# A change to a kernel

A Trainium2 kernel in Tile. Each change is traced through the code before it is run; then its result is given, and at the end why.

## The reference

~~~python
import numpy as np
import jax
import jax.numpy as jnp
def _softmax(x, axis=-1):
    return jax.nn.softmax(x, axis=axis)
def _gelu(x):
    return jax.nn.gelu(x, approximate=True)
def _silu(x):
    return jax.nn.silu(x)
def _sigmoid(x):
    return jax.nn.sigmoid(x)
def _layernorm(x, axis=-1, eps=1e-5):
    m = jnp.mean(x, axis=axis, keepdims=True)
    v = jnp.var(x, axis=axis, keepdims=True)
    return (x - m) / jnp.sqrt(v + eps)
def _scatter_add(tgt, idx, src, axis=0):
    return tgt.at[idx].add(src)
def _segment_sum(src, seg, n):
    return jax.ops.segment_sum(src, seg, n)
kernel_name = 'mk_adj_seq_d1_adj_256_870abe'
def setup_inputs(seed: int = 0):
    np.random.seed(seed)
    _w = jnp.asarray
    def _rec_inputs():
        import jax
        import jax.numpy as jnp
        _gk = jax.random.key(seed)
        x = -9.806e-05 + 1 * jax.random.normal(jax.random.fold_in(_gk, 1), (16, 1024, 256), jnp.float32)
        _a = jax.random.bernoulli(jax.random.fold_in(_gk, 2), 0.00390625, (1024, 1024))
        _a = jnp.logical_or(_a, jnp.swapaxes(_a, -1, -2))
        _a = jnp.logical_or(_a, jnp.eye(1024, dtype=bool))
        _af = _a.astype(jnp.float32)
        _af = _af * jax.random.uniform(jax.random.fold_in(_gk, 3), (1024, 1024), jnp.float32, 0.05, 0.189921)
        adj = _af
        return x, adj
    x, adj = _rec_inputs()
    def _L0_gnn_setup():
        import jax, jax.numpy as jnp
        import numpy as np
        B, C, D = (16, 128, 256)
        key = jax.random.key(seed)
        ks = jax.random.split(key, 12)
        s = 0.05
        return {'h_t': jax.random.normal(ks[0], (B, C, D), jnp.float32), 'A_a': jax.random.normal(ks[1], (C, C), jnp.float32) * s, 'A_m': jax.random.normal(ks[2], (C, C), jnp.float32) * s, 'W1': jax.random.normal(ks[3], (2 * D, D), jnp.float32) * s, 'b1': jax.random.normal(ks[4], (D,), jnp.float32) * s, 'W2': jax.random.normal(ks[5], (D, 1), jnp.float32) * s, 'b2': jax.random.normal(ks[6], (1,), jnp.float32) * s, 'Wa': jax.random.normal(ks[7], (D, D), jnp.float32) * s, 'ba': jax.random.normal(ks[8], (D,), jnp.float32) * s, 'Wm': jax.random.normal(ks[9], (D, D), jnp.float32) * s, 'bm': jax.random.normal(ks[10], (D,), jnp.float32) * s, 'beta1': jnp.float32(1.0), 'beta2': jnp.float32(1.0), 'beta3': jnp.float32(1.0)}
    _L0_gnn_all = _L0_gnn_setup()
    _L0_gnn_in = {k: v for k, v in _L0_gnn_all.items() if k in ('W1', 'b1', 'W2', 'b2', 'Wa', 'ba', 'Wm', 'bm', 'beta1', 'beta2', 'beta3', )}
    del _L0_gnn_all
    return {
        "x": x,
        "adj": adj,
        "L0_gnn_W1": _L0_gnn_in["W1"],
        "L0_gnn_b1": _L0_gnn_in["b1"],
        "L0_gnn_W2": _L0_gnn_in["W2"],
        "L0_gnn_b2": _L0_gnn_in["b2"],
        "L0_gnn_Wa": _L0_gnn_in["Wa"],
        "L0_gnn_ba": _L0_gnn_in["ba"],
        "L0_gnn_Wm": _L0_gnn_in["Wm"],
        "L0_gnn_bm": _L0_gnn_in["bm"],
        "L0_gnn_beta1": _L0_gnn_in["beta1"],
        "L0_gnn_beta2": _L0_gnn_in["beta2"],
        "L0_gnn_beta3": _L0_gnn_in["beta3"],
    }
def reference(x, adj, L0_gnn_W1, L0_gnn_b1, L0_gnn_W2, L0_gnn_b2, L0_gnn_Wa, L0_gnn_ba, L0_gnn_Wm, L0_gnn_bm, L0_gnn_beta1, L0_gnn_beta2, L0_gnn_beta3):
    import jax
    import jax.numpy as jnp
    def _L0_gnn_ref(h_t, A_a, A_m, W1, b1, W2, b2, Wa, ba, Wm, bm, beta1, beta2, beta3):
        import jax, jax.numpy as jnp
        import numpy as np
        B, C, D = (16, 128, 256)
        d = h_t.shape[-1]
        pre_u = jnp.einsum('bud,dk->buk', h_t, W1[:d])
        pre_v = jnp.einsum('bvd,dk->bvk', h_t, W1[d:])
        hidden = jax.nn.relu(pre_u[:, :, None, :] + pre_v[:, None, :, :] + b1)
        S = jax.nn.sigmoid(jnp.einsum('buvk,ko->buvo', hidden, W2)[..., 0] + b2[0])
        a_t = jnp.einsum('buv,bud->bvd', S * A_a, h_t)
        m_t = jnp.einsum('uv,bud->bvd', A_m, h_t) * h_t
        z_t = beta1 * h_t + beta2 * (jnp.einsum('bvd,de->bve', a_t, Wa) + ba) + beta3 * (jnp.einsum('bvd,de->bve', m_t, Wm) + bm)
        return z_t
    x = _L0_gnn_ref(x, adj, adj, L0_gnn_W1, L0_gnn_b1, L0_gnn_W2, L0_gnn_b2, L0_gnn_Wa, L0_gnn_ba, L0_gnn_Wm, L0_gnn_bm, L0_gnn_beta1, L0_gnn_beta2, L0_gnn_beta3)
    return x
~~~

## The kernel

This version passes the check below.

~~~python
from contextlib import ExitStack
import concourse.bass as bass
import concourse.tile as tile
from concourse import bass_isa, mybir
from concourse._compat import with_exitstack
FP = mybir.dt.float32
FR = mybir.dt.float32r
I32 = mybir.dt.int32
AF = mybir.ActivationFunctionType
ALU = mybir.AluOpType
AX = mybir.AxisListType
P = 128
@with_exitstack
def kernel_body(
    ctx: ExitStack,
    tc: tile.TileContext,
    x: bass.AP,
    xT: bass.AP,
    adj: bass.AP,
    adjT: bass.AP,
    W1: bass.AP,
    b1: bass.AP,
    W2: bass.AP,
    b2: bass.AP,
    Wa: bass.AP,
    ba: bass.AP,
    Wm: bass.AP,
    bm: bass.AP,
    beta1: bass.AP,
    beta2: bass.AP,
    beta3: bass.AP,
    out: bass.AP,
):
    nc = tc.nc
    B, N, D = x.shape
    NT = N // P
    DC = D // P
    GB = 4
    NG = B // GB
    GD = GB * D
    W = 64
    NW = P // W
    TW = 5
    E = TW * P
    S = 24
    U = W // 2
    Q = 4
    V = W // Q
    QUARTERS = [[0], [0, 1], [1, 2], [2, 3], [3]]
    RC = 5 + S
    BIG = float(N * N)
    assert D == 256 and DC == 2 and NW == 2 and S % 8 == 0 and TW == Q + 1
    const = ctx.enter_context(tc.tile_pool(name="const", bufs=1))
    dram = ctx.enter_context(tc.tile_pool(name="dram", bufs=1, space=bass.MemoryType.DRAM))
    table = [dram.tile([N, 2 * GD], FP, name=f"table{g}") for g in range(NG)]
    adj_flat = adjT.rearrange("v (u one) -> (v u) one", one=1)
    x_rows = x.rearrange("b n d -> n b d")
    xT_rows = xT.rearrange("b (c p) n -> p (b c) n", p=P)
    def load_rows(src, n, name, engine=nc.scalar, at_=None):
        t = const.tile([P, n], FP, name=name) if at_ is None else at_
        engine.dma_start(t, bass.AP(tensor=src.tensor, offset=src.offset, ap=[[0, P], [1, n]]))
        return t
    def load_weights(src, name, engine=nc.scalar):
        t = const.tile([P, DC, D], FP, name=name)
        engine.dma_start(t, src.rearrange("(c p) k -> p c k", p=P))
        return t
    w_u = load_weights(W1[0:D], "w_u")
    def fixed(shape, name, dt=FP):
        return const.tile(shape, dt, name=name)
    ones = fixed([P, 2], "ones")
    nc.vector.memset(ones[:, 0:1], 1.0)
    nc.vector.memset(ones[:, 1:2], -1.0)
    nc.scalar.activation(fixed([P, 2], "gated"), ones, AF.Sigmoid)
    ukey = fixed([P, N], "ukey")
    nc.vector.tensor_tensor_scan(ukey, ones[:, 0:1].to_broadcast([P, N]), ones[:, 1:2].to_broadcast([P, N]),
                                 float(N + 1), ALU.mult, ALU.add)
    upto = fixed([P, E], "upto")
    nc.vector.tensor_scalar(upto, ukey[:, :E], -1.0, float(N), ALU.mult, ALU.add)
    rows32 = fixed([P, 32], "rows32")
    nc.vector.transpose(rows32, upto[:, :32])
    row = rows32[:, 0:1]
    for q in range(1, P // 32):
        sl = slice(32 * q, 32 * q + 32)
        nc.vector.tensor_scalar(row[sl], row[sl], float(32 * q), None, ALU.add)
    late = fixed([P, 1], "late")
    nc.vector.tensor_scalar(late, row, float(W), None, ALU.is_ge)
    soon = fixed([P, 1], "soon")
    nc.vector.tensor_scalar(soon, row, float(W), None, ALU.is_lt)
    MID = TW // 2
    inw = fixed([P, 1], "inw")
    nc.vector.scalar_tensor_tensor(inw, late, -float(W), row, ALU.mult, ALU.add)
    from_q = fixed([P, NW * Q + 1], "from_q")
    nc.vector.tensor_scalar(from_q, upto[:, :NW * Q + 1], float(V), row, ALU.mult, ALU.is_le)
    hv = fixed([P, NW, Q, 1], "hv")
    nc.vector.tensor_tensor(hv.rearrange("p w q one -> p (w q one)"), from_q[:, :-1], from_q[:, 1:], ALU.subtract)
    mine = fixed([P, Q], "mine")
    nc.vector.tensor_tensor(mine, hv[:, 0, :, 0], hv[:, 1, :, 0], ALU.add)
    upper = fixed([P, 1], "upper")
    nc.vector.tensor_scalar(upper, inw, float(U), None, ALU.is_ge)
    since = fixed([P, 1], "since")
    nc.vector.scalar_tensor_tensor(since, upper, 2.0, mine[:, 1:2], ALU.mult, ALU.add)
    nc.vector.tensor_tensor(since, since, mine[:, 3:4], ALU.add)
    nc.vector.tensor_scalar(since, since, float(P), None, ALU.mult)
    until = fixed([P, 1], "until")
    nc.vector.tensor_scalar(until, since, float(2 * P), None, ALU.add)
    base = fixed([P, 1], "base")
    nc.vector.tensor_scalar(base, upper, float(E), None, ALU.mult)
    low_ = fixed([P, 1], "low_")
    nc.vector.tensor_scalar(low_, mine[:, 1:2], float(P), None, ALU.mult)
    second_ = fixed([P, 1], "second_")
    nc.vector.tensor_scalar(second_, mine[:, 2:3], float(P), None, ALU.mult)
    high_ = fixed([P, 1], "high_")
    nc.vector.tensor_scalar(high_, second_, -1.0, float(E), ALU.mult, ALU.add)
    sums = fixed([P, 4, NW, Q, V], "sums")
    ahead = sums[:, 0].rearrange("p w q v -> p (w q) v")
    same = hv.rearrange("p w q one -> p (w q) one").to_broadcast([P, NW * Q, V])
    nc.vector.memset(sums[:, 1:], 0.0)
    nc.vector.tensor_scalar(ahead, upto[:, :P].rearrange("p (q v) -> p q v", v=V), row, None, ALU.is_gt)
    nc.vector.tensor_tensor(ahead, ahead, same, ALU.mult)
    def of(q, n=1):
        return hv[:, :, q:q + n, :].to_broadcast([P, NW, n, V])
    nc.vector.tensor_tensor(sums[:, 0, :, 2:, :], sums[:, 0, :, 2:, :], of(2, 2), ALU.subtract)
    nc.vector.tensor_copy(sums[:, 1, :, 1:2, :], of(0))
    nc.vector.tensor_scalar(sums[:, 1, :, 2:3, :], of(3), -1.0, None, ALU.mult)
    nc.vector.tensor_copy(sums[:, 2, :, 2:3, :], of(1))
    nc.vector.tensor_tensor(sums[:, 3, :, 2:3, :], of(0), of(1), ALU.add)
    slot_of = fixed([P, NW, TW], "slot_of")
    for w in range(NW):
        nc.vector.tensor_scalar(slot_of[:, w, :], upto[:, :TW], float(P), row, ALU.mult, ALU.add)
    ident = fixed([P, P], "ident")
    nc.vector.tensor_scalar(ident, upto[:, :P], row, None, ALU.is_equal)
    place = upto[:, :W].rearrange("p (q v) -> p q v", v=V)
    slot, nth = upto, upto[:, :S]
    unit = fixed([P, P], "unit", FR)
    nc.vector.tensor_scalar(unit, upto[:, :P], 0.0, None, ALU.is_ge)
    edge = fixed([P, 1], "edge")
    nc.vector.tensor_scalar(edge, inw, 0.0, None, ALU.is_equal)
    def spread(parts, v):
        nc.vector.tensor_copy(parts, v)
        nc.vector.tensor_tensor(parts[W:], v[W:], parts[W:].bitcast(FP), ALU.subtract)
        nc.vector.tensor_scalar(parts, parts.bitcast(FP), edge, None, ALU.mult)
    b1_p = fixed([P, D], "b1_p", FR)
    bias_p = fixed([P, D], "bias_p", FR)
    uidx = const.tile([P, NT * NW, TW], I32, name="uidx")
    vidx = const.tile([P, NT * NW, TW], I32, name="vidx")
    val = const.tile([P, NT * NW, TW], FP, name="val")
    onehot = const.tile([P, NT * NW, 2 * Q, V], mybir.dt.bfloat16, name="onehot")
    whose = const.tile([P, NT * NW, E], mybir.dt.uint8, name="whose")
    thr = const.tile([P, NT], FP, name="thr")
    rest = const.tile([P, NT], FP, name="rest")
    nc.gpsimd.memset(val, 0.0)
    turns = const.tile([P, NT + 1], I32, name="turns")
    main = ctx.enter_context(ExitStack())
    gat = main.enter_context(tc.tile_pool(name="gat", bufs=1))
    one = main.enter_context(tc.tile_pool(name="one", bufs=1))
    big = main.enter_context(tc.tile_pool(name="big", bufs=2))
    hts = main.enter_context(tc.tile_pool(name="hts", bufs=NT + 2))
    hta = main.enter_context(tc.tile_pool(name="hta", bufs=2))
    wk = main.enter_context(tc.tile_pool(name="wk", bufs=3))
    lst = ExitStack()
    lists_done = lst.close
    lst = lst.enter_context(tc.tile_pool(name="lst", bufs=1))
    psc = main.enter_context(tc.tile_pool(name="psc", bufs=2, space=bass.MemoryType.PSUM))
    psa = main.enter_context(tc.tile_pool(name="psa", bufs=1, space=bass.MemoryType.PSUM))
    psm = main.enter_context(tc.tile_pool(name="psm", bufs=2, space=bass.MemoryType.PSUM))
    def small(name):
        return psm.tile([P, 512], FP, name="misc")
    def aside(vt):
        return psc.tile([P, GD], FP, name="pc") if vt < EARLY - 1 else small("pl")
    NF = 7
    at_slot, free = {}, list(range(NF))
    EARLY = 4
    fetched = []
    for i in range(NF):
        fetched.append(gat.tile([P, 2 * GD], FP, name=f"fetched{i}"))
    def lists(vt):
        key = fetched[vt + 1][:, :N] if vt < EARLY else lst.tile([P, N], FP, name="key", bufs=1)
        (nc.sync if vt < EARLY else nc.gpsimd).dma_start(key, adjT[vt * P:(vt + 1) * P, :])
        yield "load"
        R = lst.tile([P, RC], FP, name="R", bufs=4)
        top = R[:, 5:5 + S]
        count = lst.tile([P, 1], FP, name="count", bufs=4)
        unread = whose[:, vt * NW:(vt + 1) * NW, :].rearrange("p w e -> p (w e)")[:, :N]
        for c in range(0, N, N if vt < EARLY else N // 2):
            c = slice(c, c + (N if vt < EARLY else N // 2))
            nc.vector.scalar_tensor_tensor(key[:, c], key[:, c], 0.0, ukey[:, c], ALU.not_equal, ALU.mult)
            yield "op"
        yield "slot"
        nc.scalar.activation(unread, key, AF.Sign, accum_out=count)
        yield "cut"
        cand = lst.tile([P, N // P, 8], FP, name="cand", bufs=2)
        for c in range(N // P):
            nc.vector.max(cand[:, c, :], key[:, c * P:(c + 1) * P])
            if c < N // P - 1:
                yield "op"
        yield "cut"
        cut = lst.tile([P, 1], FP, name="cut", bufs=2)
        nc.vector.tensor_reduce(cut, cand[:, :, 7], AX.X, ALU.max)
        yield "op"
        keys = cand.rearrange("p c e -> p (c e)")
        nc.vector.scalar_tensor_tensor(keys, keys, cut, keys, ALU.is_ge, ALU.mult)
        yield "op"
        for s in range(0, S, 8):
            nc.vector.max(top[:, s:s + 8], keys)
            yield "op"
            if s + 8 < S:
                nc.vector.scalar_tensor_tensor(keys, keys, top[:, s + 7:s + 8], keys, ALU.is_lt, ALU.mult)
                yield "op"
        used = lst.tile([P, S], FP, name="used", bufs=4)
        nc.vector.tensor_scalar(used, top, 0.0, None, ALU.is_gt, ALU.add, accum_out=R[:, 0:1])
        yield "op"
        nc.vector.tensor_scalar(R[:, 2:3], row, float(N), float(vt * P * N), ALU.mult, ALU.add)
        yield "op"
        nc.vector.memset(R[:, 3:4], 1.0)
        yield "op"
        nc.vector.tensor_copy(R[:, 4:5], inw)
        yield "step"
        pw = aside(vt)
        for i in range(4):
            nc.tensor.matmul(pw[:, i:i + 1], sums[:, i].rearrange("p w q v -> p (w q v)"), R[:, 0:1],
                             start=True, stop=True)
        yield "wait"
        first = R[:, 1:2]
        from_ = lst.tile([P, 1], FP, name="from", bufs=4)
        nc.vector.tensor_scalar(from_, pw[:, 1:2], base, low_, ALU.add, ALU.max)
        yield "op"
        nc.vector.scalar_tensor_tensor(first, from_, high_, pw[:, 0:1], ALU.min, ALU.add)
        yield "op"
        nc.vector.tensor_scalar(from_, pw[:, 2:3], second_, since, ALU.add, ALU.max)
        yield "op"
        nc.vector.tensor_tensor(from_, pw[:, 3:4], from_, ALU.max)
        yield "op"
        held = lst.tile([P, 1], FP, name="held", bufs=4)
        nc.vector.tensor_scalar(held, first, -1.0, until, ALU.mult, ALU.add)
        yield "op"
        nc.vector.tensor_scalar(held, held, 0.0, R[:, 0:1], ALU.max, ALU.min)
        yield "op"
        nc.vector.scalar_tensor_tensor(held, first, from_, held, ALU.is_ge, ALU.mult)
        yield "op"
        nc.vector.tensor_tensor(R[:, 0:1], held, first, ALU.add)
        yield "op"
        nc.vector.tensor_tensor(rest[:, vt:vt + 1], count, held, ALU.subtract)
        yield "cut"
        mark = lst.tile([P, E], FP, name="made", bufs=1)
        nc.vector.tensor_scalar(mark, slot, R[:, 0:1], None, ALU.is_lt)
        yield "op"
        none = lst.tile([P, 1], FP, name="none", bufs=4)
        nc.vector.tensor_scalar(none, held, 0.0, float(N + 1), ALU.is_equal, ALU.mult)
        yield "op"
        nc.vector.tensor_scalar(held, held, -1.0, None, ALU.add)
        yield "op"
        nc.vector.scalar_tensor_tensor(mark, slot, first, mark, ALU.is_ge, ALU.mult)
        yield "op"
        last = lst.tile([P, 1], FP, name="last", bufs=4)
        nc.vector.scalar_tensor_tensor(used, nth, held, top, ALU.is_equal, ALU.mult, accum_out=last)
        yield "op"
        nc.vector.tensor_tensor(thr[:, vt:vt + 1], last, none, ALU.add)
        yield "op"
        RR = lst.tile([P, NW, RC], FP, name="RR", bufs=2)
        few = lst.tile([P, E], mybir.dt.uint8, name="few", bufs=2)
        yield "slot"
        for w, mine in enumerate((soon, late)):
            nc.vector.tensor_scalar(RR[:, w, :], R, mine, None, ALU.mult)
        yield "step"
        nc.gpsimd.tensor_copy(few, mark)
        for w in range(NW):
            for h in range(2):
                nc.gpsimd.dma_start(whose[h * W:(h + 1) * W, vt * NW + w, :], few[w * W:(w + 1) * W])
        pe = aside(vt)
        for j in range(TW):
            nc.tensor.matmul(pe[:, j * NW * RC:(j + 1) * NW * RC], mark[:, j * P:(j + 1) * P],
                             RR.rearrange("p w r -> p (w r)"), start=True, stop=True)
        M = NW * TW
        L = lst.tile([P, M, RC], FP, name="L", bufs=2)
        nc.scalar.copy(L.rearrange("p (w j) r -> p w j r", w=NW),
                       pe[:, :M * RC].rearrange("p (j w r) -> p w j r", w=NW, r=RC))
        yield "wait"
        s_of = lst.tile([P, M], FP, name="s_of", bufs=2)
        nc.vector.tensor_tensor(s_of, slot_of.rearrange("p w j -> p (w j)"), L[:, :, 1], ALU.subtract)
        yield "op"
        eq = lst.tile([P, M, S], FP, name="eq", bufs=1)
        nc.vector.tensor_tensor(eq, nth.unsqueeze(1).to_broadcast([P, M, S]),
                                s_of.unsqueeze(2).to_broadcast([P, M, S]), ALU.is_equal)
        yield "op"
        nc.vector.tensor_tensor(eq, eq, L[:, :, 5:], ALU.mult)
        yield "op"
        k_of = lst.tile([P, M], FP, name="k_of", bufs=2)
        nc.vector.tensor_reduce(k_of, eq, AX.X, ALU.add)
        yield "op"
        sl = slice(vt * NW, (vt + 1) * NW)
        nc.vector.tensor_scalar(uidx[:, sl].rearrange("p w j -> p (w j)"), k_of, -1.0, float(N), ALU.mult, ALU.add)
        yield "op"
        nc.vector.tensor_tensor(k_of, L[:, :, 2], k_of, ALU.subtract)
        yield "op"
        nc.vector.scalar_tensor_tensor(k_of, L[:, :, 3], -BIG, k_of, ALU.mult, ALU.add)
        yield "op"
        nc.vector.tensor_scalar(vidx[:, sl].rearrange("p w j -> p (w j)"), k_of, BIG + N, None, ALU.add)
        yield "op"
        wanted.extend((i, j) for i in range(vt * NW, (vt + 1) * NW) for j in range(TW))
        yield "cut"
        col = L.rearrange("p (w j) r -> p w j r", w=NW)
        for i in range(2):
            nc.vector.tensor_tensor(
                onehot[:, sl].rearrange("p w (q i) v -> p w q i v", i=2)[:, :, :, i, :],
                place.unsqueeze(1).to_broadcast([P, NW, Q, V]),
                col[:, :, i:i + Q, 4:5].to_broadcast([P, NW, Q, V]), ALU.is_equal)
            if i == 0:
                yield "op"
    wanted = []
    def fetch_val(n):
        for i, j in wanted[:n]:
            nc.gpsimd.indirect_dma_start(
                out=val[:, i, j:j + 1], out_offset=None, in_=adj_flat,
                in_offset=bass.IndirectOffsetOnAxis(ap=vidx[:, i, j:j + 1], axis=0),
                bounds_check=N * N - 1, oob_is_err=False)
        del wanted[:n]
    longest = const.tile([P, NT], FP, name="longest")
    def count_rest():
        most = const.tile([P, 1], FP, name="most")
        nc.vector.tensor_reduce(most, longest, AX.X, ALU.max)
        nc.vector.tensor_copy(turns[:, :NT], longest)
        nc.vector.tensor_copy(turns[:, NT:], most)
    due = {}
    def after(step, f):
        due.setdefault(step, []).append(f)
    FIRST = 6
    order = [(g, vt) for some in (range(FIRST), range(FIRST, NT)) for g in range(2) for vt in some]
    again = [(g, vt) for g, vt in order if vt >= FIRST]
    order += [(g, vt) for g in range(2, NG) for vt in range(NT)]
    hTs = {}
    aside_ = again + [(NG - 1, 0), (NG - 1, 1)]
    def load_hT(k):
        g, nt = k
        hTs[k] = hta.tile([P, GB, DC, P], FP, name="hT_") if k in aside_ else hts.tile([P, GB, DC, P], FP, name="hT")
        nc.sync.dma_start(hTs[k].rearrange("p b c n -> p (b c) n"),
                          xT_rows[:, g * GB * DC:(g + 1) * GB * DC, nt * P:(nt + 1) * P])
    def copy_h(k, engine=nc.scalar):
        g, nt = k
        engine.dma_start(table[g][nt * P:(nt + 1) * P, GD:].rearrange("n (b d) -> n b d", b=GB),
                            x_rows[nt * P:(nt + 1) * P, g * GB:(g + 1) * GB, :])
    def half_product(p, hT, wt, h, begun):
        for bb in range(2):
            for i in range(DC):
                nc.tensor.matmul(p[:, bb * D:(bb + 1) * D], hT[:, 2 * h + bb, i, :], wt[:, i, :],
                                 start=(i == 0 and not begun), stop=(i == DC - 1), skip_group_check=begun)
    def add_row(p, parts):
        nc.tensor.matmul(p, unit, parts.unsqueeze(1).to_broadcast([P, 2, D]),
                         start=True, stop=False, skip_group_check=True)
    def rows(k, tab=None):
        g, nt = k
        for h in range(2):
            step = yield
            c = slice(2 * h * D, (2 * h + 2) * D)
            p = small("p")
            half_product(p, hTs[k], w_u, h, False)
            t = big.tile([P, 2 * D], FP, name=f"tab{h}", bufs=1) if tab is None else tab[:, c]
            nc.scalar.copy(t, p)
            if h == 1 and k in again:
                del hTs[k]
            if tab is None:
                after(step + 1, lambda t=t, c=c: nc.sync.dma_start(table[g][nt * P:(nt + 1) * P, c], t))
        if tab is not None:
            after(step + 1, lambda: nc.sync.dma_start(table[g][nt * P:(nt + 1) * P, :GD], tab))
    cuts = {}
    def halves(k):
        X = cuts[k] = big.tile([P, NW, GD], FR, name="X")
        low = one.tile([P, GD], FP, name="low")
        for h in range(2):
            step = yield
            c = slice(2 * h * D, (2 * h + 2) * D)
            p = small("p")
            add_row(p, b1_p)
            half_product(p, hTs[order[k]], w_v, h, True)
            nc.scalar.copy(X[:, 0, c], p)
            nc.scalar.copy(low[:, c], p)
        after(step + (2 if k else 1), lambda: nc.vector.tensor_tensor(low, low, X[:, 0, :].bitcast(FP), ALU.subtract))
        yield
        nc.scalar.copy(X[W:, 1, :], X[W:, 0, :].bitcast(FP))
        for w in range(NW):
            yield
            nc.scalar.copy(X[(1 - w) * W:(2 - w) * W, w, :], low[w * W:(w + 1) * W])
    engines = mybir.EngineType
    main.enter_context(tc.manual_schedule(
        engines={engines.PE, engines.DVE, engines.Activation, engines.Pool, engines.SP}))
    def do(step):
        for f in due.pop(step, ()):
            f()
    def go(gen, step):
        try:
            gen.send(step)
        except StopIteration:
            pass
    T = TW * NW
    BS = NG * NT
    def where(n):
        k, s = divmod(n, T)
        w, j = divmod(s, TW)
        return k, *order[k], w, j
    def fetch(n):
        k, g, vt, w, j = where(n)
        at_slot[n] = free.pop(0)
        nc.gpsimd.indirect_dma_start(
            out=fetched[at_slot[n]], out_offset=None, in_=table[g],
            in_offset=bass.IndirectOffsetOnAxis(ap=uidx[:, vt * NW + w, j:j + 1], axis=0),
            bounds_check=N - 1, oob_is_err=False)
    def whole(pieces):
        return (said for said in pieces if said not in ("op", "slot"))
    made = [whole(lists(vt)) if vt < EARLY else lists(vt) for vt in range(NT)]
    turn = [(g, vt) for g in range(2) for vt in (*range(FIRST, NT), *range(FIRST))]
    tabs = [fetched[0][:, :GD], fetched[NF - 1][:, :GD], *(f[:, GD:] for f in fetched)]
    for i in range(NT):
        load_hT(turn[i])
        if i in (0, 1, 3, 5):
            next(made[(i + 1) // 2])
    w_v = load_weights(W1[D:2 * D], "w_v", nc.sync)
    spare = hts.tile([P, GB, DC, P], FP, name="hT").rearrange("p b c n -> p b (c n)")
    b1_b = load_rows(b1, D, "b1_b", nc.sync, spare[:, 0])
    w2_b = load_rows(W2, D, "w2_b", nc.sync)
    b2_b = load_rows(b2, 1, "b2_b", nc.sync)
    COPIES = 2
    for i in range(COPIES):
        copy_h(turn[i], nc.sync)
    script = ("r r 0 0", "r r 1 0 0", "r r 1", "r 0 0", "r r 1", "0 2 r 1", "0 0 r r", "1 2 r 1", "v r r 2", "r 1 3",
              "h 2 1 1", "h 2 2 3 u", "2 f 2 2 w h h h", "m 3 w 3 3 3")
    marks, pcs, accs, evs, hbs, LTs, lefts = {}, {}, {}, {}, {}, {}, {}
    def load_mark(q):
        marks[q] = big.tile([P, E], FR, name="mark")
        nc.scalar.copy(marks[q], whose[:, order[q // NW][1] * NW + q % NW, :])
    def warm(times):
        acc = psa.tile([P, 2, D], FP, name="acc0")
        for i in range(times):
            nc.tensor.matmul(acc, unit, b1_p.unsqueeze(1).to_broadcast([P, 2, D]), start=True, stop=True)
    m = 0
    piece = None
    parts = halves(0)
    for t, turns_ in enumerate(script):
        step = t - 100
        do(step)
        for c in turns_.split():
            if c == "r":
                if m % 2 == 0:
                    piece = rows(turn[m // 2], tabs[m // 2] if m // 2 < len(tabs) else None)
                    next(piece)
                go(piece, step)
                if m % 2 == 0 and m // 2 + COPIES < NT:
                    copy_h(turn[m // 2 + COPIES], nc.sync)
                m += 1
            elif c == "h":
                go(parts, step)
            elif c == "v":
                fetch_val(T)
                spread(b1_p, b1_b)
                next(parts)
            elif c == "f":
                for n in range(NF):
                    fetch(n)
            elif c == "u":
                fetch_val(3)
            elif c == "m":
                load_mark(0)
            elif c == "w":
                warm(6)
            else:
                next(made[int(c)], None)
    do(len(script) - 100)
    def scale_late():
        nc.vector.tensor_scalar(ba_b, ba_b, be2, None, ALU.mult)
        nc.vector.scalar_tensor_tensor(bias, bias, be3, ba_b, ALU.mult, ALU.add)
        spread(bias_p, bias)
        nc.vector.tensor_scalar(w_a, w_a, be2, None, ALU.mult)
        nc.vector.tensor_scalar(w_m, w_m, be3, None, ALU.mult)
    def expand(n):
        k, g, vt, w, j = where(n)
        pcs[n] = psc.tile([P, GD], FP, name="pc")
        for h in range(2):
            c = slice(2 * h * D, (2 * h + 2) * D)
            nc.tensor.matmul(pcs[n][:, c], marks[n // TW][:, j * P:(j + 1) * P], cuts[k][:, w, c],
                             start=True, stop=True)
    def left_adj(n):
        k, g, vt, w, j = where(n)
        i = vt * NW + w
        m = len(QUARTERS[j])
        o = max(2 * j - 1, 0)
        lefts[n] = wk.tile([P, 2, 2 * GB - 1, V], FP, name="left", bufs=5)
        nc.scalar.activation(lefts[n][:, :m, 1::GB, :],
                             onehot[:, i, o:o + m, :].unsqueeze(2).to_broadcast([P, m, GB // 2, V]),
                             AF.Copy, scale=val[:, i, j:j + 1])
    running = []
    def piece_of(r, n):
        said = next(r[0], None)
        if said is None:
            running.remove(r)
        else:
            r[1:] = said not in ("slot", "step"), n + {"load": 4, "wait": 2, "slot": 1, "step": 1}.get(said, 0)
    def fill(n, gap=True):
        for r in running:
            if r[1] == gap and r[2] <= n:
                piece_of(r, n)
                break
    def add(n):
        t = fetched[at_slot[n]][:, :GD]
        nc.vector.tensor_tensor(t, t, pcs.pop(n), ALU.add)
    def gate(n):
        m = len(QUARTERS[n % TW])
        t = fetched[at_slot[n]][:, :GD].rearrange("p (b d) -> p b d", b=GB)
        sc = wk.tile([P, GB], FP, name="sc")
        for b in range(GB):
            fill(n)
            nc.vector.scalar_tensor_tensor(t[:, b, :], t[:, b, :], 0.0, w2_b,
                                           ALU.max, ALU.mult, accum_out=sc[:, b:b + 1])
        gt = wk.tile([P, GB], FP, name="gt")
        nc.scalar.activation(gt, sc, AF.Sigmoid, bias=b2_b)
        for b in range(GB):
            nc.scalar.activation(lefts[n][:, :m, 2 * b, :], lefts[n][:, :m, 1 + b // 2 * GB, :],
                                 AF.Copy, scale=gt[:, b:b + 1])
    def aggregate(n):
        k, g, vt, w, j = where(n)
        left, f = lefts.pop(n), fetched[at_slot[n]]
        for i, q in enumerate(QUARTERS[j]):
            h, r = divmod(q, 2)
            first = j == h * MID and r == 0
            if first:
                accs[h] = psa.tile([P, 2, D], FP, name=f"acc{h}")
            for b in range(GB):
                nc.tensor.matmul(accs[h][b * 2 * V:(b + 1) * 2 * V, r, :],
                                 left[:, i, 2 * b - b % 2:2 * b - b % 2 + 2].rearrange("p k v -> p (k v)"), f[:, GD + b * D:GD + (b + 1) * D],
                                 start=first, stop=(j == q + 1), skip_group_check=True)
    def half_end(n, q):
        evs[q] = one.tile([P, 2, D], FP, name=f"ev{q}")
        nc.scalar.copy(evs[q], accs.pop(q))
    def turn_over(k, w, q, step):
        if w == 0 and q == 0:
            LTs[k] = one.tile([P, GB, 2, DC, P], FP, name="LT")
        LT = LTs[k]
        pt = small("pt").rearrange("p (r k c v) -> p r k c v", r=2, c=DC, v=V)
        ev = evs.pop(q)
        for i in range(4):
            r, c = divmod(i, DC)
            nc.tensor.transpose(pt[:, r, :, c, :], ev[:, r, c * P:(c + 1) * P], ident)
        v = slice(w * W + q * U, w * W + (q + 1) * U)
        r = (w * W + q * U) // V
        nc.scalar.copy(LT.rearrange("p b k c (r v) -> p r (b k c) v", v=V)[:, r:r + 2],
                       pt.rearrange("p r k c v -> p r (k c) v"))
        apart = k == BS - 1 and w == NW - 1
        if not apart:
            if not q:
                return
            v = slice(w * W, (w + 1) * W)
        def times_h():
            m = LT.rearrange("p (b two) k c n -> p b (two k c) n", two=2)[:, :, DC:3 * DC, v]
            h = hTs[order[k]].rearrange("p (b two) c n -> p b (two c) n", two=2)[:, :, :, v]
            nc.vector.tensor_tensor(m, m, h, ALU.mult)
            if w == NW - 1 and q == 1:
                del hTs[order[k]]
        after(step + (1 if k == BS - 1 or w else 2), times_h)
    def block_end(k):
        g, vt = order[k]
        hb = hbs[k]
        for h in range(2):
            for i, wt in ((1, w_a), (0, w_m)):
                step = yield
                if i:
                    pz = small("pz")
                    add_row(pz, bias_p)
                for bb in range(2):
                    for c in range(DC):
                        nc.tensor.matmul(pz[:, bb * D:(bb + 1) * D], LTs[k][:, 2 * h + bb, i if bb else 1 - i, c, :], wt[:, c, :],
                                         start=False, stop=(i == 0 and c == DC - 1), skip_group_check=True)
            z = pz.rearrange("p (b d) -> p b d", b=2)
            if step >= ROOM:
                z = LTs[k][:, 2 * h].rearrange("p k c n -> p (k c n)").rearrange("p (b d) -> p b d", b=2)
                nc.scalar.copy(z, pz.rearrange("p (b d) -> p b d", b=2))
            after(step + 1, lambda hb=hb[h], z=z: nc.vector.scalar_tensor_tensor(hb, hb, be1, z, ALU.mult, ALU.add))
            b = g * GB + 2 * h
            after(step + 2, lambda hb=hb[h], b=b: nc.sync.dma_start(
                out[b:b + 2, vt * P:(vt + 1) * P, :].rearrange("b p d -> p b d"), hb))
        del hbs[k], LTs[k]
    tails = [(0, W, 0), (0, W, 1), (W, U, 2), (W + U, U, 3)]
    def tail_rows(t, v, m, f):
        g, vt = order[BS - 1]
        for i in range(P // m):
            b = g * GB + i + (f * P // m if m == W else 0)
            yield hbs[BS - 1][i * m:(i + 1) * m, f, :], t[b, vt * P + v:vt * P + v + m, :]
    def tail(parts, step):
        LT, hb = LTs[BS - 1], hbs[BS - 1]
        v, m, f = parts[0]
        c = P // m
        pz = small("pz")
        n = len(parts) * D
        nc.tensor.matmul(pz[:, :n], unit, bias_p.unsqueeze(1).to_broadcast([P, len(parts), D]),
                         start=True, stop=False, skip_group_check=True)
        for i, wt in enumerate((w_m, w_a)):
            for r in range(len(parts)):
                for d in range(DC):
                    for b in range(c):
                        bb = r * c + b
                        nc.tensor.matmul(pz[b * m:(b + 1) * m, r * D:(r + 1) * D], LT[:, bb, i if bb % 2 else 1 - i, d, v:v + m],
                                         wt[:, d, :], start=False, stop=(i == 1 and d == DC - 1), skip_group_check=True)
            if i == 0:
                step = yield
        def add():
            z = hb[:, f:f + len(parts), :]
            nc.vector.scalar_tensor_tensor(z, z, be1, pz[:, :n].rearrange("p (r d) -> p r d", d=D), ALU.mult, ALU.add)
            for part in parts:
                for i, (z, o) in enumerate(tail_rows(out, *part)):
                    (nc.scalar if i % 2 else nc.sync).dma_start(o, z)
        after(step + 1, add)
    advance = {0: (3,), 2: (3,), 4: (3,)}
    start_list = dict(zip((0, 16, 48, 88), range(EARLY, NT)))
    loads, at = {}, {}
    def plan(blocks, ns):
        for k, (load, *pieces) in zip(blocks, ns):
            loads[load] = k
            at.update((n, k) for n in pieces)
    plan(turn[NT:], ((0, 1, 8), (1, 9, 11), (3, 18, 19), (8, 21, 28), (14, 29, 31), (20, 38, 39), (26, 41, 48),
                     (33, 49, 51)))
    for g, first in ((2, 60), (3, 140)):
        plan([(g, vt) for vt in range(NT)], ((first - 4 + 10 * i, first + 8 + 10 * i, first + 11 + (first + 8 + 10 * i >= 110) + 10 * i)
                                             for i in range(NT)))
    plan(again, ((103,), (113,), (125,), (133,)))
    begun = set(turn[:NT])
    end = parts = piece = last = None
    def made_rows(n):
        nonlocal piece, last
        if n in loads:
            if loads[n] in begun and loads[n][0] == 1:
                aside_.remove(loads[n])
            load_hT(loads[n])
            if loads[n] not in begun:
                copy_h(loads[n])
                begun.add(loads[n])
        if n in at:
            if at[n] != last:
                last = at[n]
                piece = rows(last)
                next(piece)
            go(piece, n)
    def products(n, k, s):
        nonlocal end, parts
        made_rows(n)
        if (s == 2 and 0 < k < BS) or n == total:
            turn_over(k - 1, 1, 1, n)
        z = 3 if n < ROOM else 4
        if z <= s < z + 4 and 0 < k < BS:
            if s == z:
                end = block_end(k - 1)
                next(end)
            go(end, n)
        if ROOM <= n < total - T:
            if s in (8, 9):
                turn_over(k, 0, s - 8, n)
        elif s == 7 and k < BS:
            turn_over(k, 0, 0, n)
        if s == 7 and k == BS - 1 or s == 8 and n < ROOM:
            turn_over(k, 0, 1, n)
        if (s == 0 and 0 < k < BS) or n == total - 1:
            turn_over(k - (s == 0), 1, 0, n)
        if n == total - 2:
            end = tail(tails[:2], n)
            next(end)
        elif n == total - 1:
            go(end, n)
        elif n >= total:
            end = tail([tails[2 + n - total]], n)
            next(end)
            go(end, n)
            go(end, n)
        later = n >= ROOM
        if k + 1 < BS and s - later in (0, 2, 3, 5, 6):
            if s == later:
                parts = halves(k + 1)
                next(parts)
            go(parts, n)
    for n in range(2):
        expand(n)
    left_adj(0)
    total = BS * T
    ROOM, MORE, PAIRS = 110, 1, 110
    ahead = NF
    add(0)
    def refill():
        nonlocal ahead
        while free and ahead < total:
            fetch(ahead)
            ahead += 1
    def gather_in(n):
        aggregate(n)
        free.append(at_slot.pop(n))
        refill()
        fetch_val(1 + (n % 3 == 0))
        if (n + 1) % TW in (0, MID + 1):
            half_end(n, 0 if (n + 1) % TW else 1)
    done = 0
    for n in range(total + 2):
        k, s = divmod(n, T)
        if n < total - 3:
            last_in = n - 1 if n % 2 or n < PAIRS else done
        else:
            last_in = n
        while done < min(last_in, total):
            gather_in(done)
            done += 1
        if n % TW == 1 and n // TW + 1 < total // TW:
            load_mark(n // TW + 1)
        if n < ROOM:
            if n + 2 < total:
                expand(n + 2)
            products(n, k, s)
        if n + 1 < total:
            add(n + 1)
        if n < total:
            gate(n)
            if n + 1 < total:
                left_adj(n + 1)
        do(n)
        if n >= ROOM and n + 2 < total:
            expand(n + 2)
        if n == 1:
            w_a = load_weights(Wa, "w_a", nc.sync)
            w_m = load_weights(Wm, "w_m", nc.sync)
            bias = load_rows(bm, D, "bias", nc.sync, spare[:, 1])
            ba_b = load_rows(ba, D, "ba_b", nc.sync, spare[:, 2])
            be1 = load_rows(beta1, 1, "be1", nc.sync)
            be2 = load_rows(beta2, 1, "be2", nc.sync)
            be3 = load_rows(beta3, 1, "be3", nc.sync)
            after(10, scale_late)
        if s in (5, 7) and k < BS - 1:
            h = s // 7
            hb = big.tile([P, 2, D], FP, name="h_blk", bufs=4)
            hbs.setdefault(k, []).append(hb)
            g, vt = order[k]
            nc.sync.dma_start(hb.rearrange("p b d -> p (b d)"),
                              table[g][vt * P:(vt + 1) * P, GD + 2 * h * D:GD + (2 * h + 2) * D])
        if n == total - 6:
            hbs[BS - 1] = hts.tile([P, GB, DC, P], FP, name="hT").rearrange("p b c n -> p b (c n)")
            for v, m, f in tails:
                for h, o in tail_rows(x, v, m, f):
                    nc.sync.dma_start(h, o)
        for i in advance.get(n, ()):
            next(made[i], None)
        if n in start_list:
            running.append([made[start_list[n]], True, n])
            piece_of(running[-1], n)
        fill(n, False)
        if n >= ROOM:
            products(n, k, s)
        if n == ROOM:
            assert not running and all(next(x, None) is None for x in made)
            lists_done()
            more = main.enter_context(tc.tile_pool(name="more", bufs=1))
            for i in range(MORE):
                free.append(len(fetched))
                fetched.append(more.tile([P, 2 * GD], FP, name=f"fetched{len(fetched)}"))
            refill()
        if n == 120:
            nc.gpsimd.partition_all_reduce(longest, rest, P, bass_isa.ReduceOp.max)
            after(n + 12, count_rest)
    do(total + 2)
    assert not due and not hTs and all(next(x, None) is None for x in made)
    main.close()
    any_left = nc.values_load(turns[0:1, NT:NT + 1], min_val=0, max_val=N,
                              skip_runtime_bounds_check_because="a count of at most N")
    with tc.If(any_left > 0):
        with ExitStack() as s2:
            fb = s2.enter_context(tc.tile_pool(name="fb", bufs=1))
            fw = s2.enter_context(tc.tile_pool(name="fw", bufs=2))
            b1_f = load_rows(b1, D, "fb_b1", nc.sync, fb.tile([P, D], FP, name="fb_b1"))
            fps = s2.enter_context(tc.tile_pool(name="fps", bufs=1, space=bass.MemoryType.PSUM))
            for vt in range(NT):
                hb = fb.tile([P, B, D], FP, name="fb_h")
                nc.sync.dma_start(hb, x_rows[vt * P:(vt + 1) * P, :, :])
                pvb = fb.tile([P, B, D], FP, name="fb_pv")
                for b in range(B):
                    hT = fw.tile([P, DC, P], FP, name="fb_hT")
                    nc.sync.dma_start(hT, xT_rows[:, b * DC:(b + 1) * DC, vt * P:(vt + 1) * P])
                    pp = fps.tile([P, D], FP, name="fb_pp")
                    for c in range(DC):
                        nc.tensor.matmul(pp, hT[:, c, :], w_v[:, c, :], start=(c == 0), stop=(c == DC - 1))
                    nc.vector.tensor_tensor(pvb[:, b, :], pp, b1_f, ALU.add)
                adj_b = fb.tile([P, N], FP, name="fb_adj")
                nc.sync.dma_start(adj_b, adjT[vt * P:(vt + 1) * P, :])
                key = fb.tile([P, N], FP, name="fb_key")
                nc.vector.scalar_tensor_tensor(key, adj_b, 0.0, ukey, ALU.not_equal, ALU.mult)
                nc.vector.scalar_tensor_tensor(key, key, thr[:, vt:vt + 1], key, ALU.is_lt, ALU.mult)
                am = fb.tile([P, 2, B, D], FP, name="fb_am")
                nc.vector.memset(am, 0.0)
                f = fb.tile([P, 2 * GD], FP, name="fb_f")
                nc.vector.memset(f, 0.0)
                n_turns = nc.values_load(turns[0:1, vt:vt + 1], min_val=0, max_val=N,
                                         skip_runtime_bounds_check_because="a count of at most N")
                with tc.For_i(0, n_turns, 1):
                    top = fw.tile([P, 8], FP, name="fb_top")
                    nc.vector.max(top, key)
                    idx = fw.tile([P, 1], I32, name="fb_idx")
                    nc.vector.tensor_scalar(idx, top[:, 0:1], -1.0, float(N), ALU.mult, ALU.add)
                    v1 = fw.tile([P, 1], FP, name="fb_val")
                    pick = fw.tile([P, N], FP, name="fb_pick", bufs=1)
                    nc.vector.scalar_tensor_tensor(pick, ukey, top[:, 0:1], adj_b, ALU.is_equal, ALU.mult,
                                                   accum_out=v1)
                    nc.vector.scalar_tensor_tensor(key, key, top[:, 0:1], key, ALU.is_lt, ALU.mult)
                    for g in range(NG):
                        nc.gpsimd.indirect_dma_start(
                            out=f, out_offset=None, in_=table[g],
                            in_offset=bass.IndirectOffsetOnAxis(ap=idx, axis=0),
                            bounds_check=N - 1, oob_is_err=False)
                        sc = fw.tile([P, GB], FP, name="fb_sc")
                        for b in range(GB):
                            hid = fw.tile([P, D], FP, name="fb_hid")
                            nc.vector.tensor_tensor(hid, f[:, b * D:(b + 1) * D], pvb[:, g * GB + b, :], ALU.add)
                            nc.vector.scalar_tensor_tensor(hid, hid, 0.0, w2_b, ALU.max, ALU.mult,
                                                           accum_out=sc[:, b:b + 1])
                        wt = fw.tile([P, GB], FP, name="fb_wt")
                        nc.scalar.activation(wt, sc, AF.Sigmoid, bias=b2_b)
                        nc.vector.tensor_scalar(wt, wt, v1, None, ALU.mult)
                        for b in range(GB):
                            hu = f[:, GD + b * D:GD + (b + 1) * D]
                            gb = g * GB + b
                            nc.vector.scalar_tensor_tensor(am[:, 0, gb, :], hu, v1, am[:, 0, gb, :],
                                                           ALU.mult, ALU.add)
                            nc.vector.scalar_tensor_tensor(am[:, 1, gb, :], hu, wt[:, b:b + 1], am[:, 1, gb, :],
                                                           ALU.mult, ALU.add)
                nc.vector.tensor_tensor(am[:, 0], am[:, 0], hb, ALU.mult)
                ob = out[:, vt * P:(vt + 1) * P, :].rearrange("b p d -> p b d")
                nc.sync.dma_start(hb, ob)
                for b in range(B):
                    pt = fps.tile([P, 2, DC, P], FP, name="fb_pt")
                    lt = fw.tile([P, 2, DC, P], FP, name="fb_lt")
                    for k in range(2):
                        for c in range(DC):
                            nc.tensor.transpose(pt[:, k, c, :], am[:, k, b, c * P:(c + 1) * P], ident)
                    nc.vector.tensor_copy(lt, pt)
                    pz = fps.tile([P, D], FP, name="fb_pz")
                    for k, w in enumerate((w_m, w_a)):
                        for c in range(DC):
                            nc.tensor.matmul(pz, lt[:, k, c, :], w[:, c, :],
                                             start=(k == 0 and c == 0), stop=(k == 1 and c == DC - 1))
                    nc.vector.tensor_tensor(hb[:, b, :], pz, hb[:, b, :], ALU.add)
                nc.sync.dma_start(ob, hb)
_W = ["W1", "b1", "W2", "b2", "Wa", "ba", "Wm", "bm", "beta1", "beta2", "beta3"]
_OUTS = [((16, 1024, 256), "float32")]
def kernel(**inputs):
    import numpy as _np
    import concourse.bacc as _bacc
    import concourse.tile as _tile
    from concourse import mybir as _mybir
    from concourse.bass_utils import run_bass_kernel_spmd as _run
    nc = _bacc.Bacc("TRN2", target_bir_lowering=False, num_devices=1)
    x, adj = _np.asarray(inputs["x"]), _np.asarray(inputs["adj"])
    laid = {"x": x, "xT": x.transpose(0, 2, 1), "adj": adj, "adjT": adj.T}
    for name in _W:
        a = _np.asarray(inputs["L0_gnn_" + name])
        laid[name] = a if name in ("W1", "Wa", "Wm") else a.reshape(-1)
    arrays, args = {}, []
    for name, a in laid.items():
        a = _np.ascontiguousarray(a)
        arrays[f"in_{name}_dram"] = a
        args.append(nc.dram_tensor(f"in_{name}_dram", a.shape, _mybir.dt.from_np(a.dtype), kind="ExternalInput").ap())
    for i, (shape, dtype) in enumerate(_OUTS):
        dt = _mybir.dt.from_np(_np.dtype(dtype))
        args.append(nc.dram_tensor(f"out_{i}_dram", shape, dt, kind="ExternalOutput").ap())
    with _tile.TileContext(nc) as tc:
        kernel_body(tc, *args)
    r = _run(nc, [arrays], core_ids=[0])
    return r.results[0]["out_0_dram"]
~~~

## The check

Each version is built for the chip and then run in the instruction-level simulator with its race detector on. The run must end, and the outputs must be finite and agree with the reference within bounds. A version can fail by a data race, a semaphore race, a deadlock, NaN or inf, wrong values, a read of memory that it has not written, or a refusal by the build. The simulator fills memory that was never written with NaN and refuses most reads of bytes that still belong to an earlier tile. Tile gives a tile its slot at its first write; tiles of one tag take their slots in the order in which the code first writes them, while other ready work may be reordered; a deadlock over slots is found when the kernel is built.

## Change 1, to the kernel above

~~~diff
--- before.py
+++ after.py
@@ -154,7 +154,7 @@
     gat = main.enter_context(tc.tile_pool(name="gat", bufs=1))
     one = main.enter_context(tc.tile_pool(name="one", bufs=1))
     big = main.enter_context(tc.tile_pool(name="big", bufs=2))
-    hts = main.enter_context(tc.tile_pool(name="hts", bufs=NT + 2))
+    hts = main.enter_context(tc.tile_pool(name="hts", bufs=1))
     hta = main.enter_context(tc.tile_pool(name="hta", bufs=2))
     wk = main.enter_context(tc.tile_pool(name="wk", bufs=3))
     lst = ExitStack()
@@ -167,7 +167,7 @@
         return psm.tile([P, 512], FP, name="misc")
     def aside(vt):
         return psc.tile([P, GD], FP, name="pc") if vt < EARLY - 1 else small("pl")
-    NF = 7
+    NF = 8
     at_slot, free = {}, list(range(NF))
     EARLY = 4
     fetched = []
@@ -325,13 +325,25 @@
         due.setdefault(step, []).append(f)
     FIRST = 6
     order = [(g, vt) for some in (range(FIRST), range(FIRST, NT)) for g in range(2) for vt in some]
-    again = [(g, vt) for g, vt in order if vt >= FIRST]
+    again = [(g, vt) for g, vt in order if vt >= FIRST or g == 1]
     order += [(g, vt) for g in range(2, NG) for vt in range(NT)]
     hTs = {}
     aside_ = again + [(NG - 1, 0), (NG - 1, 1)]
+    NH = NT
+    def hT_places(pool, n, first=0):
+        return [pool.tile([P, GB, DC, P], FP, name=f"hT{first + i}") for i in range(n)]
+    hT_free = hT_places(hts, NH)
+    hT_of = {}
+    def drop_hT(k):
+        del hTs[k]
+        if k in hT_of:
+            hT_free.append(hT_of.pop(k))
     def load_hT(k):
         g, nt = k
-        hTs[k] = hta.tile([P, GB, DC, P], FP, name="hT_") if k in aside_ else hts.tile([P, GB, DC, P], FP, name="hT")
+        if k in aside_:
+            hTs[k] = hta.tile([P, GB, DC, P], FP, name="hT_")
+        else:
+            hTs[k] = hT_of[k] = hT_free.pop(0)
         nc.sync.dma_start(hTs[k].rearrange("p b c n -> p (b c) n"),
                           xT_rows[:, g * GB * DC:(g + 1) * GB * DC, nt * P:(nt + 1) * P])
     def copy_h(k, engine=nc.scalar):
@@ -356,7 +368,7 @@
             t = big.tile([P, 2 * D], FP, name=f"tab{h}", bufs=1) if tab is None else tab[:, c]
             nc.scalar.copy(t, p)
             if h == 1 and k in again:
-                del hTs[k]
+                drop_hT(k)
             if tab is None:
                 after(step + 1, lambda t=t, c=c: nc.sync.dma_start(table[g][nt * P:(nt + 1) * P, c], t))
         if tab is not None:
@@ -413,7 +425,8 @@
         if i in (0, 1, 3, 5):
             next(made[(i + 1) // 2])
     w_v = load_weights(W1[D:2 * D], "w_v", nc.sync)
-    spare = hts.tile([P, GB, DC, P], FP, name="hT").rearrange("p b c n -> p b (c n)")
+    spare_ = hT_free.pop(0)
+    spare = spare_.rearrange("p b c n -> p b (c n)")
     b1_b = load_rows(b1, D, "b1_b", nc.sync, spare[:, 0])
     w2_b = load_rows(W2, D, "w2_b", nc.sync)
     b2_b = load_rows(b2, 1, "b2_b", nc.sync)
@@ -469,6 +482,7 @@
         spread(bias_p, bias)
         nc.vector.tensor_scalar(w_a, w_a, be2, None, ALU.mult)
         nc.vector.tensor_scalar(w_m, w_m, be3, None, ALU.mult)
+        hT_free.append(spare_)
     def expand(n):
         k, g, vt, w, j = where(n)
         pcs[n] = psc.tile([P, GD], FP, name="pc")
@@ -551,7 +565,7 @@
             h = hTs[order[k]].rearrange("p (b two) c n -> p b (two c) n", two=2)[:, :, :, v]
             nc.vector.tensor_tensor(m, m, h, ALU.mult)
             if w == NW - 1 and q == 1:
-                del hTs[order[k]]
+                drop_hT(order[k])
         after(step + (1 if k == BS - 1 or w else 2), times_h)
     def block_end(k):
         g, vt = order[k]
@@ -612,12 +626,12 @@
         for k, (load, *pieces) in zip(blocks, ns):
             loads[load] = k
             at.update((n, k) for n in pieces)
-    plan(turn[NT:], ((0, 1, 8), (1, 9, 11), (3, 18, 19), (8, 21, 28), (14, 29, 31), (20, 38, 39), (26, 41, 48),
-                     (33, 49, 51)))
+    plan(turn[NT:], ((0, 1, 8), (1, 9, 12), (9, 18, 19), (13, 22, 28), (20, 29, 32), (29, 38, 39), (33, 42, 48), (40, 49, 51)))
     for g, first in ((2, 60), (3, 140)):
-        plan([(g, vt) for vt in range(NT)], ((first - 4 + 10 * i, first + 8 + 10 * i, first + 11 + (first + 8 + 10 * i >= 110) + 10 * i)
+        plan([(g, vt) for vt in range(NT)], ((first - 4 + 10 * i, first + 8 + 10 * i, first + 12 + 10 * i)
                                              for i in range(NT)))
-    plan(again, ((103,), (113,), (125,), (133,)))
+    plan([(1, vt) for vt in range(FIRST)], [(37 + 10 * i,) for i in range(FIRST)])
+    plan([(g, vt) for g in range(2) for vt in range(FIRST, NT)], ((103,), (113,), (125,), (133,)))
     begun = set(turn[:NT])
     end = parts = piece = last = None
     def made_rows(n):
@@ -675,7 +689,7 @@
         expand(n)
     left_adj(0)
     total = BS * T
-    ROOM, MORE, PAIRS = 110, 1, 110
+    ROOM, MORE, LISTS = 10, 3, 110
     ahead = NF
     add(0)
     def refill():
@@ -694,7 +708,7 @@
     for n in range(total + 2):
         k, s = divmod(n, T)
         if n < total - 3:
-            last_in = n - 1 if n % 2 or n < PAIRS else done
+            last_in = n - 1 if n % 2 or n < ROOM else done
         else:
             last_in = n
         while done < min(last_in, total):
@@ -732,7 +746,7 @@
             nc.sync.dma_start(hb.rearrange("p b d -> p (b d)"),
                               table[g][vt * P:(vt + 1) * P, GD + 2 * h * D:GD + (2 * h + 2) * D])
         if n == total - 6:
-            hbs[BS - 1] = hts.tile([P, GB, DC, P], FP, name="hT").rearrange("p b c n -> p b (c n)")
+            hbs[BS - 1] = hT_free.pop(0).rearrange("p b c n -> p b (c n)")
             for v, m, f in tails:
                 for h, o in tail_rows(x, v, m, f):
                     nc.sync.dma_start(h, o)
@@ -744,14 +758,11 @@
         fill(n, False)
         if n >= ROOM:
             products(n, k, s)
-        if n == ROOM:
+        if n == LISTS:
             assert not running and all(next(x, None) is None for x in made)
             lists_done()
             more = main.enter_context(tc.tile_pool(name="more", bufs=1))
-            for i in range(MORE):
-                free.append(len(fetched))
-                fetched.append(more.tile([P, 2 * GD], FP, name=f"fetched{len(fetched)}"))
-            refill()
+            hT_free.extend(hT_places(more, MORE, NH))
         if n == 120:
             nc.gpsimd.partition_all_reduce(longest, rest, P, bass_isa.ReduceOp.max)
             after(n + 12, count_rest)
~~~

### Trace

1. The diff in order.
- `hts` goes from `bufs=NT + 2` rotating slots to `bufs=1`, with named tiles `hT0`..`hT7`.
- `NF` goes from 7 to 8 gather buffers.
- `again` also takes (1,0)..(1,5), which puts them in `aside_` (tag `hT_`, 2 slots).
- New code: `hT_places`, `hT_free`, `hT_of`, `drop_hT`. `load_hT` pops a place, and the two `del hTs` become `drop_hT`.
- `spare` comes from `hT_free`; `scale_late` gives it back.
- `plan` has new load and piece numbers and a reload of (1,0)..(1,5).
- `ROOM` goes from 110 to 10, `PAIRS` becomes `ROOM`, and `LISTS` = 110 closes `lst` and adds three places from `more`.
- The last `hbs` pops a place.

2. Space. One hT is 4·2·128·4 = 4096 B. `hts` falls from 40960 to 32768 B; `gat` grows from 57344 to 65536 B. The net is zero. `more` now holds 3·4096 = 12288 B instead of 8192 B, in the space `lst` leaves. `lst` in bytes: key 4096, made 2560, L about 2368, few 1280, eq 960, R 512, RR 512, cand 512, used 384, and about 960 of small tags: about 14.1 KB. The 12288 B fit in what is vacated.

3. Can `hT_free.pop(0)` meet an empty list? At the start (0,6),(0,7) go to `hta`; (0,0)..(0,5) take hT0..hT5; `spare_` takes hT6; one remains. `drop_hT(order[k])` runs in `times_h` of `turn_over(k,1,1)`, called at n = 10(k+1)+2, so at `do(10k+13)`. Running count: n=10 spare back, 2; 13, 23, 33 give 5; load 37, 4; 43, 5; 47, 4; 53, 5; 56 and 57, 3; 63, 4; 66 and 67, 2; 73, 3; 76 and 77, 1; 83, 2; 86 and 87, 0; 93, 1; 96, 0; 103, 1; 106, 0; 110 adds 3; 113, 4; 116, 3; 123, 4; 125 and 126, 2; 133, 1. Then 153 gives 2 and 156 takes one; each later load at 10i+6 follows a drop at 10i+3. The pop at 314 has places from the last blocks. Zero is touched but never passed.

4. Is each place rewritten only after its readers? A place returns to the list after `times_h`, the last traced read, and it stays the same tile, so write-after-read is tracked. `spare_` is appended after `bias` and `ba_b` are used, and is first popped at 47.

5. The `hT_` tag has two slots. Loads: (1,6) 0, (1,7) 1, (1,0) 9, (1,1) 13, (1,2) 20, (1,3) 29, (1,4) 33, (1,5) 40. Ends: 8, 12, 19, 28, 32, 39, 48, 51. The load at 9 follows the end at 8, 13 follows 12, 20 follows 19, 29 follows 28, 33 follows 32, 40 follows 39. At 103 and 113 come (0,6) and (0,7), dropped at 133 and 143; (3,0) and (3,1) load at 136 and 146. No third live tile appears.

6. Does the reload at 37, 47, .., 87 take the right branch? The block is in `begun` with g = 1, so `aside_.remove` runs once and a place is popped. `halves` for (1,0), block 6, starts at n=51; for (1,5), block 11, at 101. Both follow their loads. On the first pass `drop_hT` finds no `hT_of` entry and only deletes. The keys of `loads` and of `at` are all distinct.

7. Are table rows written before gathers? (1,5) has pieces at 49 and 51, so its last store is at `do(52)`. With 8 buffers, gathering 52 issues fetch 60; in pairs that is n=55. Table 2 ends at 142 against fetch 160 at 155; table 3 ends at 222 against fetch 240.

8. Does the deeper prefetch reach `uidx` too early? Fetch 40 falls at n=35, since gathers 32 and 33 are made there; the old rate gave 33+7 at 35 too. Fetch 10 falls at n=4, and `made[1]` finished in the script, where "1" occurs nine times. Lists 4, started at 0, needs some 25 steps. `val` entries leave `wanted` at the same mean rate, three or two per pair, ahead of `left_adj`.

9. Transition into the pair regime. At n=9 `last_in` is 8, so gather 7 is done; n=10 gathers none; n=11 gathers 8 and 9. `turn_over(0,1,0)` at n=10 pops ev0 of gather 7. `turn_over(0,1,1)` at 12 pops ev1 of gather 9. In block 1, ev0 of gather 12 appears at 15 and is popped at 18; ev1 of gather 14 appears at 17 and is popped at 19; gather 17 rewrites ev0 at 19, after 18. `lefts` holds at most four of five buffers.

10. `block_end` now always takes the `step >= ROOM` path: `z` overwrites `LTs[k][:, 2 * h]`. The matmuls that read `2 * h + bb` for both i come before the copy. Before the last block, the last reader of z is at s=8 in `do`, before `turn_over(k,0,0)` writes the next `LT` in `products` at s=8.

11. PSUM with lists still running: `misc` has two slots. `pz` lives from s=4 to 5 and from 6 to 7. Other users there: rows pieces fall at s = 8, 9, 2 (from n=18), halves matmuls at s = 1, 3, transposes at 8, 9, 0, 2. None meets a live `pz`. The lists' `pw` may hold the other slot; `pe` is copied at once, and `pw` of that list is read before. Lists 4 is past its `pw` around n=14, while lists 5, started at 16, reaches its own near 28. Live tiles stay at two. ScalarE reading PSUM and VectorE reading SBUF `z` are legal operands; bank pairs of two engines are ordered by tile dependencies, as the Trainium skill requires for one bank and quadrant.

12. `expand(n + 2)` after `do(n)`: at n=9 it makes 11 early, at n=10 it makes 12 after `add(11)`, so `pc` has a free slot of its two. `halves(k+1)` at s = 1, 3, 4, 6, 7 reads `low` after the subtraction at `do` of s=5. `tab0` stored at 19 is rewritten at 22.

13. End and lists: `assert not running` stays at 110, and the pacing of `fill` is unchanged. Every hT loaded is dropped, so `not hTs` holds.

14. The riskiest access is the place reuse at 87, 96 and 106, with an empty list after each; it is closed by `drop_hT(order[k])` at 83, 93 and 103. The second risk is the two `misc` slots, whose list timing is estimated rather than exact. No fault is certain; the forecast is a pass.

Verdict before the run: it passes the check (chance of passing: 80 in 100).

### Result

The version produced NaN or inf.

~~~text
NonfiniteError: fetched7_174 has 13824 nan elements, 42.1875%
~~~

## Trying a fix

The message names `fetched7`: 13824 elements, 42.1875% of 32768, so 54 of 128 rows of a 256-column read. `NF = 8` makes `script` issue `fetch(7)`, w = 1, j = 2, a middle tile with gaps. Gap rows carry index N; `bounds_check=N - 1` skips them, so old bytes remain. Sixteen "r" pieces use eight `tabs`: left halves of buffers 0 and 7, right halves of 0..5. Buffer 7's right half is never written, and `aggregate` likely meets NaN there. Previously gather 7 reused an emptied buffer. A repair must write that half first. Buffer 5's left half and buffer 6 likewise depend on full tiles. Memsets close all three; reordering `tabs` would only move the hole.

~~~diff
--- before.py
+++ after.py
@@ -174,4 +174,6 @@
     for i in range(NF):
         fetched.append(gat.tile([P, 2 * GD], FP, name=f"fetched{i}"))
+    for t in (fetched[EARLY + 1][:, :GD], fetched[EARLY + 2], fetched[NF - 1][:, GD:]):
+        nc.gpsimd.memset(t, 0.0)
     def lists(vt):
         key = fetched[vt + 1][:, :N] if vt < EARLY else lst.tile([P, N], FP, name="key", bufs=1)
~~~

Every half of the eight buffers now has finite bytes before its first gather: `tabs` and the four `key` loads cover the rest, and skipped rows keep zeros or old finite values, whose `left` columns are zero. The memsets add no space and precede the gathers in Pool order, with Tile ordering the overlapping writes. The remaining risk is a later fault that the early stop hid, in place reuse or the moved `ROOM`; the counts of places and stores hold on recount. Chance of passing: 84 in 100.

The patched version passed the check.

The pass bears out that the unwritten right half of `fetched7`, the buffer in the message, was the fault, and the memsets cure it; the patched version was not run on a chip. They keep the whole change. They touch no half that a `key` load or one of the eight `tabs` in use writes. The memsets of `fetched[5][:, :GD]` and `fetched[6]` were not tested alone, so their need is not proven.

## Why change 1 failed

The code decides it: with `oob_is_err=False` a skipped row of `fetched` keeps its old bytes, and zero times NaN is NaN. Before the change, the first j = 2 gather in window 1 went into a buffer that already held finite data. On a chip, not run, the outcome depends on leftover SBUF bits: finite ones vanish against the zero weight, NaN or inf do not.

The trace in hindsight. Step 1 listed "`NF` goes from 7 to 8 gather buffers", but later steps tested only its space, in step 2, and its timing, in steps 7 and 8. No step asked who first writes each half of each buffer, nor which rows a gather skips.

The lines were printed: `oob_is_err=False`, the `tabs` list, `key = fetched[vt + 1][:, :N]` and `for n in range(NF)`. In the passing kernel fetch 2, also j = 2, went to `fetched2`, whose left half held a key and whose right half held table rows. `fetched5` and `fetched6` were not fully written there either, but first took j = 0 and j = 1, likely without gaps for this input. The extra buffer at n = 110 first took fetch 115, again j = 0.

Step 14 ranked place reuse and `misc` slots as the main risks and did not list this one. Step 11 gives the `rows` pieces from n=18 as s = 8, 9, 2, but the plan `(40, 49, 51)` also puts one at s = 1; it meets no live `pz`, so this slip did no harm. The patched version keeps the schedule of steps 3, 7 and 8, whose recounted numbers hold.

To carry over. When a change adds a buffer filled by an indirect DMA with `oob_is_err=False`, list which bytes of it have an earlier writer and which gather uses it first, since a skipped row keeps its old bytes and a zero weight does not cancel NaN.
